# A change to a kernel

A Trainium2 kernel in raw Bass. Each change is traced through the code before it is run; then its result is given, and at the end why.

## The kernel

This version passes the check below. Parts that the changes do not touch are left out, as marked.

~~~python
from contextlib import ExitStack
import concourse.bass as bass
from concourse import mybir
F32 = mybir.dt.float32
F16 = mybir.dt.float16
BF16 = mybir.dt.bfloat16
I32 = mybir.dt.int32
ALU = mybir.AluOpType
ACT = mybir.ActivationFunctionType
AX = mybir.AxisListType
P = 128
D = 512
KB = D // P
SEQ = 256
TILES = SEQ // P
GROUPS = 8
H = 4
TAPS = 4
FBLK = 14
XBC = 6
E = 4
R = 8
# ... lines 23 to 52 left out
class Chain:
    def __init__(self, eng, sem, per):
        self.eng, self.sem, self.per = eng, sem, per
    def group(self, g):
        self.g, self.k = g, 0
    def __call__(self, ins, wait=True):
        self.k += 1
        ins.then_inc(self.sem, 1)
# ... lines 61 to 64 left out
def build(nc, x, w_in, w_dt, w_out, w_gate, w_up, w_down, w_lin, w_gl, lora_b, cols, rows, ln_rows, out):
# ... lines 66 to 68 left out
    with ctx:
        def sb(name, shape, dt=F32):
            return ctx.enter_context(nc.sbuf_tensor(name, shape, dt))
# ... lines 72 to 74 left out
        def sem(name):
            if name not in made:
                made[name] = ctx.enter_context(nc.semaphore(name))
            return made[name]
# ... lines 79 to 95 left out
        tri = sb("tri", [P, P])
        below = sb("below", [P, P])
        ones = sb("ones", [P, P])
# ... lines 99 to 106 left out
        hn = sb("hn", [P, TILES, D])
        ht = sb("ht", [P, 2, KB, SEQ], F16)
        xbc = sb("xbc", [P, XBC, SEQ])
        sz = sb("silu_z", [P, H, SEQ])
# ... lines 111 to 113 left out
        s_a = sb("small_a", [P, 2, TILES])
        dts = sb("dts", [P, 6, TILES, H])
        a_t = sb("a_t", [P, TILES, H])
# ... lines 117 to 125 stand in the diff
        y_scales = sb("y_scales", [P, 3])
        y_top, y_scale, y_inv = [y_scales[:, n:n + 1] for n in range(3)]
        ss = sb("sumsq", [P, 2, TILES])
# ... lines 129 to 133 left out
        rows_1, rows_2, rows_3 = [t.bitcast(F16).rearrange("p (t s d) -> p t s d", t=TILES, s=2)
                                  for t in (ra[:].rearrange("p t h q -> p (t h q)"),
# ... lines 136 to 139 left out
        first_xw, first_ce = [act[:, 2 * m:2 * m + 2].rearrange("p r s q -> p (r s q)").bitcast(F32)
# ... lines 141 to 165 left out
        WA = [ps("wa0"), ps("wa1"), ps("wa2")]
        WC = ps("wc")
        T_IN, T_GATE, T_UP, T_DOWN, T_LIN, T_OUT = range(6)
# ... lines 169 to 200 left out
        def gram_of(t):
            bank, at = {T_IN: (0, 0), T_GATE: (0, 1), T_UP: (1, 1), T_DOWN: (0, 2), T_LIN: (1, 2), T_OUT: (0, 3)}[t]
            return ACC[bank][:, at * P:(at + 1) * P]
        def head(g):
            return g == 0
        def bank(g, n):
            return WA[n] if head(g) else WA[[2, 0, 1][n]]
        def in_bank(b):
# ... lines 209 to 216 stand in the diff
            return bank(g, [2, 0][j])
        def conv_in(g, c):
            if head(g) and c >= 2:
                return first_conv[:, c - 2]
            return in_bank(c // 2)[:, c % 2 * SEQ:(c % 2 + 1) * SEQ]
        def halved(g):
            return g >= 2
# ... lines 224 to 230 stand in the diff
            return g == GROUPS - 2
        def u_bank(g, j):
            return ACC[j] if alone(g) else WA[j] if held(g) else WC
        def h3_of(g):
            return hn if alone(g) else h3
# ... lines 236 to 241 stand in the diff
        wo_loaded = sem("wo_loaded")
        small_loaded, lora_loaded = sem("small_loaded"), sem("lora_loaded")
# ... lines 244 to 249 stand in the diff
                eng.wait_ge(s, g * per - per + k)
        block = ctx.enter_context(nc.Block())
        def steps(step):
# ... lines 253 to 256 left out
        def _(sp):
            def load_piece(n):
# ... lines 259 to 261 left out
                sp.dma_start(raw_of(n), v).then_inc(s_piece[n], 16)
            sp.dma_start(xa[:], x_g[0]).then_inc(x_loaded, 16)
            sp.dma_start(lnt[:, 0], ln_rows[:, 0:D].broadcast_to([P, D])).then_inc(ln1_loaded, 16)
            sp.dma_start(dt_raw, w_dt).then_inc(dt_loaded, 16)
            for n in IN:
                load_piece(n)
            sp.dma_start(rowt[:], rows.broadcast_to([P, 16])).then_inc(small_loaded, 16)
            sp.dma_start(colt[:], cols).then_inc(small_loaded, 16)
            load_piece(GATE[0])
            load_piece(UP[0])
            sp.dma_start(lnt[:, 1], ln_rows[:, D:2 * D].broadcast_to([P, D])).then_inc(ln2_loaded, 16)
            for n in range(UP[0] + 1, DOWN[0]):
                load_piece(n)
            sp.wait_ge(sem("h0_ready"), 2)
            sp.dma_start(xa[:], x_g[1]).then_inc(x_loaded, 16)
            sp.dma_start(wo, w_out.rearrange("k p n -> p k n")).then_inc(wo_loaded, 16)
            sp.dma_start(gl_raw, w_gl).then_inc(lora_loaded, 16)
            sp.dma_start(lora_raw, lora_b).then_inc(lora_loaded, 16)
            for n in range(DOWN[0], len(PIECES)):
                load_piece(n)
# ... lines 282 to 287 stand in the diff
            def a_t1(g):
                sp.wait_ge(sem("z_ps_ready"), g * 2)
                sp.wait_ge(sem("dt_ps_ready"), g)
                for j in range(TILES):
                    sp.wait_ge(sem("hn_split"), g * 2 + j - 1)
                    transposed(ht, rows_1, j, ht_loaded)
            def a_t2(g):
                prev(g - 1, FBLK, FBLK, sp, sem("gu_ready"))
                for j in range(TILES):
                    sp.wait_ge(sem("h2_split"), g * 2 + j - 1)
                    transposed(h2t[g % 2], rows_2, j, h2t_loaded)
            def c_x(g):
                if alone(g):
                    sp.wait_ge(sem("h0_ready"), g * 2 + 2)
                elif g > 0:
                    sp.wait_ge(sem("out_ready"), g * 2)
                if g == 0:
                    wait_split(sp, order)
                sp.dma_start(x1_of(g)[:], x_g[g]).then_inc(xc_loaded, 16)
            def c_t3(g):
                prev(g, 2, 2, sp, sem("u_ps_ready"))
                for j in range(TILES):
                    sp.wait_ge(sem("h3_split"), g * 2 + j + 1)
                    transposed(h3t, rows_3, j, h3t_loaded)
            def c_store(g):
                for j in range(TILES):
                    sp.wait_ge(sem("out_ready"), g * 2 + j + 1)
# ... lines 315 to 325 stand in the diff
                if b is not None and alone(b):
                    c_x(b)
                if c is not None:
                    c_store(c)
                if b is not None and not alone(b):
# ... lines 331 to 333 left out
            sp.wait_ge(stored, 16 * TILES * GROUPS)
        @block.gpsimd
        def _(pool):
            nc.gpsimd.memset(ident[:], 0.0).then_inc(masks_made, 1)
            nc.gpsimd.memset(tri[:], 1.0).then_inc(masks_made, 1)
            nc.gpsimd.memset(below[:], 1.0).then_inc(masks_made, 1)
            nc.gpsimd.memset(ones[:], 1.0).then_inc(masks_made, 1)
# ... lines 341 to 356 left out
            def inv_std(chain, dst, var, factor, shift, ready):
                chain(nc.gpsimd.tensor_scalar(dst, var, factor, shift, ALU.mult, ALU.add))
                nc.gpsimd.tensor_tensor(dst, dst, c_half[:, 0:dst.shape[1]], ALU.pow).then_inc(ready, 1)
            def a_norm(g):
                pool.wait_ge(sem("stats_a_ready"), g + 1)
                chain_n.group(g)
# ... lines 363 to 376 stand in the diff
                        .then_inc(sem("tdt_ready"), 1)
            def a_xd(g):
                pool.wait_ge(sem("o_ps_ready"), g * 2)
                pool.wait_ge(sem("xbc_ready"), g * 3 + 1)
                for h in range(H):
                    nc.gpsimd.tensor_scalar(y[:, h], xbc[:, 0], rowt[:, 4 + h:5 + h], None, ALU.mult)\
                        .then_inc(sem("xd_ready"), 1)
            def a_xw(g):
                pool.wait_ge(sem("w0_ready"), g + 1)
                pool.wait_ge(sem("tok_ready"), g + 1)
                prev(g, 2, 2, pool, sem("y_ps_ready"))
# ... lines 388 to 390 left out
            def a_ce(g):
                pool.wait_ge(sem("exp_ready"), g * 3 + 3)
# ... lines 393 to 409 left out
            def last_norm(n, j, scale):
                pool.wait_ge(sem("last_stats_ready"), 2 * n + j - 1)
                inv_std(chain_last, s_a[:, 0, j:j + 1], mv_a[:, j, 1:2], 1.0 / scale ** 2, EPS / scale ** 2,
                        sem("last_rstd_ready"))
            def step(a, b, c):
                if c is not None and alone(c):
                    return
                if c is not None:
                    chain_c.group(c)
                    norm_c(c, 1, 1.0)
                if b is not None:
# ... lines 421 to 431 stand in the diff
                        a_norm(a + 1)
                    a_rms(a)
                if c is not None and not held(c):
# ... lines 435 to 459 left out
        def _(eng):
            chain_a = Chain(eng, sem("act_a"), 2)
            def prep_a():
                eng.wait_ge(small_loaded, 32)
                nc.scalar.activation(neg_a[:], rowt[:, 0:4], ACT.Exp).then_inc(sem("exp_a_log"), 1)
            def small_hi(t):
                raw, w = (dt_raw, dt_w) if t == T_IN else (gl_raw, gl_w)
                eng.wait_ge(sem("small_scaled"), 1 + (t == T_LIN))
                nc.scalar.activation(w[:, 0], raw, ACT.Copy).then_inc(sem("small_hi"), 1)
# ... lines 469 to 476 left out
            def prepare(f):
# ... lines 478 to 481 left out
                if f >= 12:
                    eng.wait_ge(sem("o_ps_ready"), 4)
                    for k in range(2 * f - 24, 2 * f - 22):
                        eng.wait_ge(sem("out_split"), k)
                        nc.scalar.activation(woh[:, k, 0], wo[:, k], ACT.Copy, scale=sv[:, T_OUT:T_OUT + 1])\
                            .then_inc(sem("out_hi"), 1)
            def a_t1(g):
                for b in range(2):
                    eng.wait_ge(sem("ht_ps_ready"), b + 1)
                    nc.scalar.activation(ht[:, 0, 2 * b:2 * b + 2].rearrange("p k s -> p (k s)"),
# ... lines 492 to 498 stand in the diff
                    eng.wait_ge(sem("centered"), g * 2 + j + 1)
                    nc.scalar.activation(rows_1[:, j, 0], centered(g)[:, j], ACT.Copy, scale=s_a[:, 1, j:j + 1])\
                        .then_inc(sem("hn_hi"), 1)
            def a_conv(g, b):
                eng.wait_ge(sem("xbc_ps_ready"), g * 3 + b + 1)
                src = in_bank(b)
# ... lines 505 to 511 stand in the diff
                    prev(g - 1, 32, 32, eng, h2t_loaded)
                for m in range(2):
                    c = 2 * b + m
                    nc.scalar.activation(xbc[:, c], src[:, m * SEQ:(m + 1) * SEQ], ACT.Identity,
                                         bias=conv_b[:, c:c + 1],
                                         scale=cw[:, c * TAPS + TAPS - 1:c * TAPS + TAPS])\
                        .then_inc(sem("tap_ready"), 1)
                if head(g) and b > 0:
                    nc.scalar.activation(first_conv[:, 2 * b - 2:2 * b],
                                         src[:].rearrange("p (m s) -> p m s", m=2), ACT.Copy)\
                        .then_inc(sem("conv_in_ready"), 1)
            def a_silu(g, b):
                eng.wait_ge(sem("conv_ready"), g * XBC + 2 * b + 2)
                nc.scalar.activation(xbc[:, 2 * b:2 * b + 2], xbc[:, 2 * b:2 * b + 2], ACT.Silu)\
                    .then_inc(sem("xbc_ready"), 1)
            def a_z(g, b):
                eng.wait_ge(sem("z_ps_ready"), g * 2 + b + 1)
                prev(g, 2, 2, eng, sem("y_ready"))
                nc.scalar.activation(sz[:, 2 * b:2 * b + 2], z_bank(g, b)[:].rearrange("p (m s) -> p m s", m=2),
                                     ACT.Silu, scale=inv_in).then_inc(sem("sz_ready"), 1)
            def first_xd():
                for h in range(H):
                    nc.scalar.activation(y[:, h], xbc[:, 0], ACT.Copy, scale=rowt[:, 4 + h:5 + h])\
                        .then_inc(sem("xd_ready"), 1)
            def a_dt(g):
                eng.wait_ge(sem("dtv_ready"), g + 1)
                chain_a(nc.scalar.activation(dts[:, 1], dts[:, 0], ACT.Abs))
                chain_a(nc.scalar.activation(dts[:, 2], dts[:, 1], ACT.Exp, scale=-1.0))
                nc.scalar.activation(dts[:, 3], dts[:, 2], ACT.Ln, bias=1.0).then_inc(sem("log_ready"), 1)
            def a_tok(g):
                eng.wait_ge(sem("tok_ps_ready"), g + 1)
                prev(g, 2, 2, eng, sem("y_ps_ready"))
# ... lines 544 to 557 stand in the diff
                    .then_inc(sem("state_ready"), 1)
            def a_y_hi(g):
                if not halved(g):
                    return
                eng.wait_ge(sem("y_scale_ready"), g - 1)
                for j in range(TILES):
                    q = slice(j * P, j * P + P)
                    nc.scalar.activation(y_halves[:, 0, :, q], y[:, :, q], ACT.Copy, scale=y_scale)\
# ... lines 566 to 576 left out
            def a_t2(g):
                for b in range(2):
                    eng.wait_ge(sem("h2t_ps_ready"), b + 1)
                    nc.scalar.activation(h2t[0][:, 0, 2 * b:2 * b + 2].rearrange("p k s -> p (k s)"),
                                         GU[b][:], ACT.Copy).then_inc(sem("h2t_hi"), 1)
            def b_silu(g, f):
# ... lines 583 to 585 left out
                else:
                    prev(g, FBLK, FBLK - 1 + f, eng, sem("act_ready"))
                nc.scalar.activation(sg[:, f % 2], GU[f % 2][:, 0:SEQ], ACT.Silu, scale=inv_gate)\
                    .then_inc(sem("sg_ready"), 1)
            def b_hi(g, f):
# ... lines 591 to 593 left out
                else:
                    prev(g, FBLK, last_in_slot(f) + 1, eng, sem("down_done"))
                nc.scalar.activation(act[:, slot(f), 0], sg[:, f % 2], ACT.Copy)\
                    .then_inc(sem("act_hi"), 1)
            def c_hi3(g):
                for j in range(TILES):
                    eng.wait_ge(sem("h3_ready"), g * 2 + j + 1)
                    nc.scalar.activation(rows_3[:, j, 0], h3[:, j], ACT.Copy).then_inc(sem("h3_hi"), 1)
            def last_t3(j):
                eng.wait_ge(sem("last_t3_ps_ready"), j + 1)
                eng.wait_ge(sem("u_ps_ready"), LAST * 2)
                nc.scalar.activation(h3t[:, 0, :, j * P:(j + 1) * P], T3_LAST[j][:].rearrange("p (k q) -> p k q", k=KB),
                                     ACT.Copy).then_inc(sem("last_t3_hi"), 1)
            def c_zt(g):
# ... lines 608 to 610 left out
                prev(g, 2, 2, eng, sem("u_ps_ready"))
                nc.scalar.activation(zt.rearrange("p s q -> p (s q)"), WC[:].bitcast(BF16)[:, 0:2 * SEQ], ACT.Copy)\
                    .then_inc(sem("zt_ready"), 1)
            def c_u(g, j):
                eng.wait_ge(sem("u_ps_ready"), g * 2 + j + 1)
# ... lines 616 to 623 stand in the diff
            C_AT = {4: lambda g: c_hi3(g), 7: lambda g: c_zt(g),
                    10: lambda g: held(g) or c_u(g, 0), 11: lambda g: held(g) or c_u(g, 1)}
            def last():
# ... lines 627 to 688 left out
        def _(dve):
# ... lines 690 to 757 left out
            def prep_small(t, part):
# ... lines 759 to 762 left out
                else:
                    dve.wait_ge(sem("small_hi"), 1 + n)
                    nc.vector.tensor_tensor(w[:, 1], raw, w[:, 0], ALU.subtract).then_inc(small_split, 1)
# ... lines 766 to 775 left out
            def lower_halves(units):
                for u in units:
                    t = matrix_of[u]
                    dve.wait_ge(sem("hi_done"), u + 1)
                    nc.vector.scalar_tensor_tensor(Wh[:, u, 1], W[:, u + SHIFT], sv[:, t:t + 1], Wh[:, u, 0],
                                                   ALU.mult, ALU.subtract).then_inc(split, 1)
            def prepare(f):
# ... lines 783 to 787 left out
                if f >= 12:
                    for k in range(2 * f - 24, 2 * f - 22):
                        dve.wait_ge(sem("out_hi"), k + 1)
                        nc.vector.scalar_tensor_tensor(woh[:, k, 1], wo[:, k], sv[:, T_OUT:T_OUT + 1], woh[:, k, 0],
                                                       ALU.mult, ALU.subtract).then_inc(sem("out_split"), 1)
                if f == 13:
                    prep_lora()
            def stats(chain, src, st, mv, done):
                for j in range(TILES):
                    chain(nc.vector.bn_stats(st[:, j], src[:, j]), wait=j == TILES - 1)
                chain(nc.vector.bn_aggr(mv[:, 0], st[:, 0]), wait=False)
                nc.vector.bn_aggr(mv[:, 1], st[:, 1]).then_inc(done, 1)
            def a_stats(g):
                dve.wait_ge(x_loaded, g * 16 + 16)
                prev(g, 1, 1, dve, sem("rstd_a_ready"))
                chain_stats.group(g)
                stats(chain_stats, xa, stats_a, mv_a, sem("stats_a_ready"))
            def first_norm():
                dve.wait_ge(sem("stats_a_ready"), 1)
                for j in range(TILES):
                    nc.vector.scalar_tensor_tensor(hn[:, j], xa[:, j], mv_a[:, j, 0:1], lnt[:, 0],
                                                   ALU.subtract, ALU.mult).then_inc(sem("centered"), 1)
# ... lines 810 to 814 left out
            def a_center(g):
                dve.wait_ge(sem("stats_a_ready"), g + 1)
                for j in range(TILES):
                    nc.vector.scalar_tensor_tensor(centered(g)[:, j], xa[:, j], mv_a[:, j, 0:1], lnt[:, 0],
                                                   ALU.subtract, ALU.mult).then_inc(sem("centered"), 1)
            def a_h0(g):
                dve.wait_ge(sem("rstd_a_ready"), g + 1)
                prev(g, 1, 1, dve, sem("h1b_ready"))
                for j in range(TILES):
                    nc.vector.tensor_scalar(h01[:, j], xa[:, j], mv_a[:, j, 0:1], s_a[:, 0, j:j + 1],
                                            ALU.subtract, ALU.mult).then_inc(sem("h0_ready"), 1)
            def a_t1(g):
                for b in range(2):
                    dve.wait_ge(sem("ht_hi"), b + 1)
                    nc.vector.tensor_tensor(ht[:, 1, 2 * b:2 * b + 2].rearrange("p k s -> p (k s)"), WA[b][:],
                                            ht[:, 0, 2 * b:2 * b + 2].rearrange("p k s -> p (k s)"),
                                            ALU.subtract).then_inc(sem("ht_ready"), 1)
            def a_lo1(g):
                for j in range(TILES):
                    dve.wait_ge(sem("hn_hi"), g * 2 + j - 1)
                    nc.vector.scalar_tensor_tensor(rows_1[:, j, 1], centered(g)[:, j], s_a[:, 1, j:j + 1], rows_1[:, j, 0],
                                                   ALU.mult, ALU.subtract).then_inc(sem("hn_split"), 1)
            def a_conv(g, b):
                dve.wait_ge(sem("tap_ready"), g * XBC + 2 * b + 2)
                if head(g) and b > 0:
                    dve.wait_ge(sem("conv_in_ready"), b)
                for k in range(TAPS - 1):
                    late = TAPS - 1 - k
                    for m in range(2):
                        c = 2 * b + m
                        ins = nc.vector.scalar_tensor_tensor(
                            xbc[:, c, late:], conv_in(g, c)[:, 0:SEQ - late], cw[:, c * TAPS + k:c * TAPS + k + 1],
                            xbc[:, c, late:], ALU.mult, ALU.add)
                        if k == TAPS - 2:
                            ins.then_inc(sem("conv_ready"), 1)
                        elif m == 1:
                            chain_a(ins)
                        else:
                            ins.then_inc(sem("conv_part"), 1)
                    if k < TAPS - 2:
                        dve.wait_ge(sem("conv_part"), g * 6 + b * 2 + k + 1)
            def a_dtv(g):
                dve.wait_ge(sem("dt_ps_ready"), g + 1)
                nc.vector.scalar_tensor_tensor(
                    dts[:, 0], WC[:, 0:TILES * H].rearrange("p (t h) -> p t h", h=H), inv_dt,
                    rowt[:, 8:12].unsqueeze(1).broadcast_to([P, TILES, H]), ALU.mult, ALU.add)\
                    .then_inc(sem("dtv_ready"), 1)
            def a_dt(g):
                dve.wait_ge(sem("log_ready"), g + 1)
                v, e, log, t, s = dts[:, 0], dts[:, 2], dts[:, 3], dts[:, 1], dts[:, 5]
                chain_a(nc.vector.tensor_scalar(t, e, 0.2, -0.25, ALU.mult, ALU.add))
                for c in (0.0, 1.0 / 3, -0.5, 1.0):
                    if c:
                        chain_a(nc.vector.scalar_tensor_tensor(t, t, c, e, ALU.add, ALU.mult))
                    else:
                        chain_a(nc.vector.tensor_tensor(t, t, e, ALU.mult))
                chain_a(nc.vector.tensor_tensor(t, t, log, ALU.subtract))
                chain_a(nc.vector.scalar_tensor_tensor(s, e, SERIES, t, ALU.is_lt, ALU.mult))
                chain_a(nc.vector.tensor_tensor(s, s, log, ALU.add))
                chain_a(nc.vector.scalar_tensor_tensor(dts[:, 4], v, 0.0, s, ALU.max, ALU.add))
                nc.vector.tensor_tensor(a_t[:], dts[:, 4], neg_a[:].unsqueeze(1).broadcast_to([P, TILES, H]),
                                        ALU.mult).then_inc(sem("a_ready"), 1)
            def flat(t):
                return t.rearrange("p h q -> p (h q)")
# ... lines 879 to 886 stand in the diff
                    dve.wait_ge(sem("w0_ready"), g + 1)
            def a_att(g, j):
                dve.wait_ge(sem("att_ps_ready"), g * 2 + j + 1)
                nc.vector.tensor_tensor(flat(dec[:, j]), flat(dec[:, j]), att_bank(g, j)[:], ALU.mult)\
                    .then_inc(sem("attw_ready"), 1)
            def a_y(g, j):
                dve.wait_ge(sem("y_ps_ready"), g * 2 + j + 1)
                dve.wait_ge(sem("xd_ready"), g * 4 + 4)
                dve.wait_ge(sem("sz_ready"), g * 2 + 2)
                q = slice(j * P, j * P + P)
                chain_a(nc.vector.tensor_tensor(y[:, :, q], bank(g, j)[:].rearrange("p (h q) -> p h q", h=H),
                                                y[:, :, q], ALU.add))
                nc.vector.tensor_tensor(y[:, :, q], y[:, :, q], sz[:, :, q], ALU.mult)\
                    .then_inc(sem("y_ready"), 1)
# ... lines 901 to 922 left out
            def a_y_lo(g):
                if not halved(g):
                    return
                for j in range(TILES):
                    q = slice(j * P, j * P + P)
                    dve.wait_ge(sem("y_hi"), g * 2 + j - 3)
                    nc.vector.scalar_tensor_tensor(y_halves[:, 1, :, q], y[:, :, q], y_scale, y_halves[:, 0, :, q],
                                                   ALU.mult, ALU.subtract).then_inc(sem("y_split"), 1)
            def a_h1(g, j):
                dve.wait_ge(sem("o_ps_ready"), g * 2 + j + 1)
                if halved(g):
                    ins = nc.vector.scalar_tensor_tensor(h01[:, j], o_bank(g, j)[:], y_inv, h01[:, j], ALU.mult, ALU.add)
                else:
                    ins = nc.vector.tensor_tensor(h01[:, j], o_bank(g, j)[:], h01[:, j], ALU.add)
                ins.then_inc(sem("h1_ready"), 1)
# ... lines 938 to 947 left out
            def a_lo2(g):
                for j in range(TILES):
                    dve.wait_ge(sem("h2_hi"), g * 2 + j - 1)
                    nc.vector.scalar_tensor_tensor(rows_2[:, j, 1], hn[:, j], ss[:, 1, j:j + 1], rows_2[:, j, 0],
                                                   ALU.mult, ALU.subtract).then_inc(sem("h2_split"), 1)
            def a_t2(g):
                for b in range(2):
                    dve.wait_ge(sem("h2t_hi"), b + 1)
                    nc.vector.tensor_tensor(h2t[0][:, 1, 2 * b:2 * b + 2].rearrange("p k s -> p (k s)"), GU[b][:],
                                            h2t[0][:, 0, 2 * b:2 * b + 2].rearrange("p k s -> p (k s)"),
                                            ALU.subtract).then_inc(sem("h2t_ready"), 1)
# ... lines 959 to 977 left out
            def c_stats1(g):
                dve.wait_ge(sem("mlp_ready"), g * 2 + 2)
                prev(g, 3, 3, dve, sem("rstd_c_ready"))
                stats(chain_c, mlp, stats_c, mv_c, sem("stats_c_ready"))
            def c_norm(g, n, src, dst, ready):
                dve.wait_ge(sem("rstd_c_ready"), g * 3 + n)
                for j in range(TILES):
                    nc.vector.tensor_scalar(dst[:, j], src[:, j], mv_c[:, j, 0:1], s_c[:, j:j + 1],
                                            ALU.subtract, ALU.mult).then_inc(ready, 1)
# ... lines 987 to 1006 left out
            def last_center(n, j, src, ready):
                dve.wait_ge(sem("last_rstd_ready"), 2 * n + j - 1)
                nc.vector.tensor_scalar(hn[:, j], src[:, j], mv_a[:, j, 0:1], s_a[:, 0, j:j + 1],
                                        ALU.subtract, ALU.mult).then_inc(ready, 1)
            def last_x1(j):
# ... lines 1012 to 1015 left out
                nc.vector.tensor_tensor(xa[:, j], xa[:, j], hn[:, j], ALU.add).then_inc(sem("last_x1_ready"), 1)
                dve.wait_ge(sem("last_x1_ready"), j + 1)
                last_stats(xa, j)
            def last_t3(j):
                dve.wait_ge(sem("last_t3_hi"), j + 1)
                nc.vector.tensor_tensor(h3t[:, 1, :, j * P:(j + 1) * P], T3_LAST[j][:].rearrange("p (k q) -> p k q", k=KB),
                                        h3t[:, 0, :, j * P:(j + 1) * P], ALU.subtract).then_inc(sem("last_t3_split"), 1)
            def last_out(j):
                last_center(3, j, hn, sem("last_n3_ready"))
                dve.wait_ge(sem("last_n3_ready"), j + 1)
                nc.vector.tensor_tensor(hn[:, j], hn[:, j], xa[:, j], ALU.add).then_inc(sem("out_ready"), 1)
            def c_route(g):
                dve.wait_ge(sem("lg_ps_ready"), g + 1)
                src = WC[:, 0:TILES * (E + E * R)].rearrange("p (t n) -> p t n", t=TILES)
# ... lines 1030 to 1032 left out
                nc.vector.tensor_copy(zs[:], src[:, :, E:]).then_inc(sem("zs_ready"), 1)
# ... lines 1034 to 1037 left out
                for e in range(1, E):
                    ins = nc.vector.tensor_tensor(seen[:, :, e:e + 1], seen[:, :, e - 1:e], eq[:, :, e:e + 1], ALU.max)
                    if e < E - 1:
                        chain_c(ins)
                    else:
                        ins.then_inc(sem("seen_ready"), 1)
# ... lines 1044 to 1054 left out
                prev(g, 1, 1, dve, sem("zt_ps_ready"))
                chain_c(nc.vector.tensor_copy(zp[:, :, 2:5], copies(zs[:], 3)))
                chain_c(nc.vector.tensor_tensor(zr[:], zs[:], zp[:, :, 2], ALU.subtract))
                chain_c(nc.vector.tensor_copy(zp[:, :, 0:2], copies(zr[:], 2)))
                nc.vector.tensor_tensor(zp[:, :, 5], zr[:], zp[:, :, 0], ALU.subtract)\
# ... lines 1060 to 1063 left out
            def c_out(g):
                c_norm(g, 3, h3, h3, sem("n3_ready"))
                for j in range(TILES):
# ... lines 1067 to 1074 stand in the diff
            NEXT_AT = {8: lambda g: a_stats(g), 9: lambda g: a_center(g), 11: lambda g: a_lo1(g)}
            C_AT = {0: lambda g: c_stats1(g), 1: lambda g: c_x1(g), 3: lambda g: c_stats2(g), 4: lambda g: (c_h3(g), c_lo3(g)),
                    6: lambda g: c_route(g), 12: lambda g: held(g) or c_stats3(g), 13: lambda g: held(g) or c_out(g)}
            def step(a, b, c):
                if c is not None and alone(c):
                    return
                if c is not None:
                    chain_c.group(c)
                if a is not None:
# ... lines 1084 to 1186 left out
        def _(pe):
            def mm(dst, left, right, start, stop):
                return nc.tensor.matmul(dst, left, right, start=start, stop=stop)
# ... lines 1190 to 1228 left out
            def a_t1(g):
                pe.wait_ge(sem("hn_ready"), 2)
                for b in range(2):
                    transposed(hn, WA[b], b, sem("ht_ps_ready"))
# ... lines 1233 to 1239 left out
            def a_in(g, b):
# ... lines 1241 to 1244 left out
                prev(g, 2, 2, pe, sem("h1_ready"))
                channels(g, (2 * b, 2 * b + 1), in_bank(b), sem("xbc_ps_ready"))
            def a_dt(g):
                if head(g):
                    pe.wait_ge(sem("ht_ready"), 2)
                    pe.wait_ge(small_split, 1)
                else:
                    pe.wait_ge(ht_loaded, g * 32)
                    prev(g - 2, 2, 2, pe, sem("u_ready"))
                for j in range(TILES):
                    last = split_product(WC[:, j * H:(j + 1) * H], [tokens(ht, k, j) for k in range(KB)],
                                         [[dt_w[:, s, k] for s in range(2)] for k in range(KB)])
                last.then_inc(sem("dt_ps_ready"), 1)
            def a_z(g, b):
                if not head(g):
                    pe.wait_ge(sem("conv_ready"), g * XBC + 2 * b + 2)
                channels(g, (6 + 2 * b, 7 + 2 * b), z_bank(g, b), sem("z_ps_ready"))
            def a_tok(g):
                pe.wait_ge(sem("xbc_ready"), g * 3 + 1)
                pe.wait_ge(sem("conv_ready"), g * XBC + (2 if head(g) else XBC))
                for n, (c, j) in enumerate([(0, 0), (0, 1), (1, 0)]):
                    last = nc.tensor.transpose(bank(g, 2)[:, n * P:(n + 1) * P], xbc[:, c, j * P:(j + 1) * P], ident[:])
# ... lines 1267 to 1289 stand in the diff
            def a_state(g):
                pe.wait_ge(sem("attw_ready"), g * 2 + 1)
                pe.wait_ge(sem("xw_ready"), g + 1)
                mm(bank(g, 2)[:], tok[:, 2], flat(xw_of(g)), True, True).then_inc(sem("st_ps_ready"), 1)
            def a_y(g, j):
                if j == 0:
                    if head(g):
                        pe.wait_ge(sem("attw_ready"), 1)
                    pe.wait_ge(sem("exp_ready"), g * 3 + 3)
                    mm(bank(g, 0)[:], tok[:, 0], flat(dec[:, 0]), True, True).then_inc(sem("y_ps_ready"), 1)
                else:
                    pe.wait_ge(sem("attw_ready"), g * 2 + 2)
                    pe.wait_ge(sem("state_ready"), g + 1)
                    pe.wait_ge(sem("ce_ready"), g + 1)
                    mm(bank(g, 1)[:], tok[:, 1], flat(dec[:, 1]), True, False)
                    for h in range(H):
                        last = mm(bank(g, 1)[:, h * P:(h + 1) * P], xw_of(g)[:, h], ce_of(g)[:, h], False, h == H - 1)
                    last.then_inc(sem("y_ps_ready"), 1)
            def a_y_spread(g):
                if not halved(g):
                    return
                pe.wait_ge(sem("y_diag_ready"), g - 1)
                mm(bank(g, 1)[:, 0:P], ones[:], y_diag, True, True).then_inc(sem("y_spread_ready"), 1)
            def a_o(g, j):
                if halved(g):
                    pe.wait_ge(sem("y_split"), g * 2 + j - 3)
                    if j == 0:
                        pe.wait_ge(sem("state_ready"), g + 1)
                        pe.wait_ge(sem("out_split"), KB)
                    split_product(o_bank(g, j)[:], [[y_halves[:, s, k, j * P:(j + 1) * P] for s in range(2)]
                                                    for k in range(KB)],
                                  [[woh[:, k, s] for s in range(2)] for k in range(KB)])\
                        .then_inc(sem("o_ps_ready"), 1)
                    return
                pe.wait_ge(sem("y_ready"), g * 2 + j + 1)
                if j == 0:
                    pe.wait_ge(sem("state_ready"), g + 1)
                for k in range(KB):
                    last = mm(o_bank(g, j)[:], y[:, k, j * P:(j + 1) * P], wo[:, k], k == 0, k == KB - 1)
                last.then_inc(sem("o_ps_ready"), 1)
            def a_t2(g):
                pe.wait_ge(sem("h2_ready"), 2)
                for b in range(2):
                    transposed(hn, GU[b], b, sem("h2t_ps_ready"))
            def b_gu(g, f):
# ... lines 1335 to 1340 left out
                else:
                    prev(g, FBLK, FBLK - 1 + f, pe, sem("prod_ready"))
# ... lines 1343 to 1352 left out
            def b_down(g, f):
                if f == 0:
                    prev(g, 2, 2, pe, sem("mlp_ready"))
# ... lines 1356 to 1365 left out
            def last_t3(j):
# ... lines 1367 to 1371 left out
                for k in range(KB):
                    last = nc.tensor.transpose(T3_LAST[j][:, k * P:(k + 1) * P], hn[:, j, k * P:(k + 1) * P], ident[:])
                last.then_inc(sem("last_t3_ps_ready"), 1)
            def c_logits(g):
                if not alone(g):
# ... lines 1377 to 1383 stand in the diff
                        pe.wait_ge(sem("last_t3_split"), j + 1)
                    last = split_product(WC[:, j * n:(j + 1) * n], [tokens(h3t, k, j) for k in range(KB)],
                                         [[gl_w[:, s, k] for s in range(2)] for k in range(KB)])
                last.then_inc(sem("lg_ps_ready"), 1)
            def c_zt(g):
                pe.wait_ge(sem("zm_ready"), g + 1)
                bank = WC[:].bitcast(BF16)
                for j in range(TILES):
                    q = slice(j * P, (j + 1) * P)
                    for n in range(2):
                        last = nc.tensor.transpose(bank[:, n * SEQ:(n + 1) * SEQ][:, q],
# ... lines 1395 to 1411 left out
            def last():
# ... lines 1413 to 1421 left out
                c_linear(LAST, 1, (2, 3))
                pe.wait_ge(sem("zt_ready"), GROUPS)
# ... lines 1424 to 1431 stand in the diff
            C_AT = {6: lambda g: c_logits(g), 7: lambda g: c_zt(g),
                    10: lambda g: held(g) or c_u(g, 0), 11: lambda g: held(g) or c_u(g, 1)}
            def step(a, b, c):
                if c is not None and alone(c):
                    return
                for f in range(FBLK):
# ... lines 1438 to 1441 left out
                    if b is not None:
# ... lines 1443 to 1456 left out
            def first():
# ... lines 1458 to 1463 left out
                a_in(0, 0)
                a_dt(0)
# ... lines 1466 to 1476 stand in the diff
                a_att(0, 1)
                grams(GATE[3], UP[3])
                a_y(0, 0)
                a_state(0)
                spread(1)
                a_y(0, 1)
                pe.wait_ge(wo_loaded, 16)
                a_o(0, 0)
# ... lines 1485 to 1535 left out
~~~

## The check

Each version is built for the chip and then run in the instruction-level simulator with its race detector on. The run must end, and the outputs must be finite and agree with the reference within bounds. A version can fail by a data race, a semaphore race, a deadlock, NaN or inf, wrong values, a read of memory that it has not written, or a refusal by the build. The simulator fills memory that was never written with NaN and refuses most reads of bytes that still belong to an earlier tile.

## Change 1, to the kernel above

~~~diff
--- before.py
+++ after.py
@@ -117,9 +117,10 @@
         ra = sb("ra", [P, TILES, H, P])
         dec = sb("dec", [P, TILES, H, P])
         w0 = sb("w0", [P, H])
+        cs_row = sb("cs_row", [TILES * H, P])
+        cs_col = sb("cs_col", [P, TILES, H])
         tdt = hn[:].rearrange("p t (h q) -> p t h q", h=H)
         xw = hn[:, 0].rearrange("p (h q) -> p h q", h=H)
-        ce = hn[:, 1].rearrange("p (h q) -> p h q", h=H)
         y = sb("y", [P, H, SEQ])
         y_halves = ra[:].rearrange("p t h q -> p (t h q)").bitcast(F16).rearrange("p (s h q) -> p s h q", s=2, h=H)
         y_diag = tok[:, 0]
@@ -209,8 +210,8 @@
             return WA[[2, 0, 1][b]]
         def z_bank(g, b):
             return GU[b] if head(g) else bank(g, b)
-        def dec_bank(g, n):
-            return bank(g, [0, 1, 0][n])
+        def dec_bank(n):
+            return WA[[0, 1, 0][n]]
         def att_bank(g, j):
             return bank(g, [2, 1][j])
         def o_bank(g, j):
@@ -224,7 +225,7 @@
         def xw_of(g):
             return first_xw if head(g) else xw
         def ce_of(g):
-            return first_ce if head(g) else ce
+            return first_ce if head(g) else ra[:, 1]
         def alone(g):
             return g == GROUPS - 1
         def held(g):
@@ -236,6 +237,7 @@
         def x1_of(g):
             return xa if alone(g) else x1
         T3_LAST = [WC, GU[0]]
+        cs_col_ps, cs_row_ps = WC[:, TILES * H:2 * TILES * H], WC[0:TILES * H, P:2 * P]
         LAST = GROUPS - 1
         split, small_split = sem("split"), sem("small_split")
         s_piece = [sem(f"piece{n}_loaded") for n in range(len(PIECES))]
@@ -244,6 +246,7 @@
         ln1_loaded, ln2_loaded, dt_loaded = sem("ln1_loaded"), sem("ln2_loaded"), sem("dt_loaded")
         x_loaded, xc_loaded, stored = sem("x_loaded"), sem("xc_loaded"), sem("stored")
         ht_loaded, h2t_loaded, h3t_loaded = sem("ht_loaded"), sem("h2t_loaded"), sem("h3t_loaded")
+        cs_loaded = sem("cs_loaded")
         masks_made = sem("masks_made")
         def prev(g, per, k, eng, s):
             if g > 0:
@@ -282,6 +285,10 @@
             def transposed(dst, rows, j, done):
                 sp.dma_start_transpose(dst[:, :, :, j * P:(j + 1) * P].rearrange("p s k q -> p (s k) q"),
                                        rows[:, j].rearrange("p s d -> p (s d)")).then_inc(done, 16)
+            def a_cs(g):
+                sp.wait_ge(sem("cs_row_ready"), g)
+                for n in range(TILES * H):
+                    sp.dma_start(ra[:, n // H, n % H], cs_row[n:n + 1].unsqueeze(1).broadcast_to([1, P, P])).then_inc(cs_loaded, 16)
             def a_x(g):
                 sp.wait_ge(sem("h0_ready"), g * 2)
                 sp.dma_start(xa[:], x_g[g]).then_inc(x_loaded, 16)
@@ -315,11 +322,12 @@
                     sp.dma_start(out_g[g, j], h3_of(g)[:, j]).then_inc(stored, 16)
             def step(a, b, c):
                 following = a is not None and a + 1 < GROUPS
-                if following:
-                    a_x(a + 1)
+                if a is not None:
+                    a_cs(a)
                 if c is not None and not alone(c):
                     c_t3(c)
                 if following:
+                    a_x(a + 1)
                     a_t1(a + 1)
                 if a is not None:
                     a_t2(a)
@@ -363,14 +371,20 @@
                 inv_std(chain_n, s_a[:, 1], mv_a[:, :, 1], 1.0 + EPS, EPS * EPS, sem("rstd2_a_ready"))
                 inv_std(chain_n, s_a[:, 0], mv_a[:, :, 1], 1.0, EPS, sem("rstd_a_ready"))
             def a_scan_in(g):
-                pool.wait_ge(sem("a_ready"), g + 1)
-                for j in range(TILES):
-                    if j == 0:
-                        prev(g, 3, 3, pool, sem("dec_ps_ready"))
+                pool.wait_ge(sem("a_ready"), 1)
+                for j in range(TILES):
                     nc.gpsimd.tensor_tensor(ra[:, j], tri[:].unsqueeze(1).broadcast_to([P, H, P]),
                                             a_t[:, j].unsqueeze(2).broadcast_to([P, H, P]), ALU.mult)\
                         .then_inc(sem("ra_ready"), 1)
+            def a_diff(g):
+                pool.wait_ge(sem("cs_col_ready"), g)
+                pool.wait_ge(cs_loaded, g * TILES * H * 16)
+                prev(g, 2, 2, pool, sem("y_ps_ready"))
+                for j in range(TILES):
+                    nc.gpsimd.tensor_tensor(dec[:, j], ra[:, j], cs_col[:, j].unsqueeze(2).broadcast_to([P, H, P]),
+                                            ALU.subtract).then_inc(sem("diff_ready"), 1)
             def a_tdt(g):
+                pool.wait_ge(sem("a_ready"), g + 1)
                 for j in range(TILES):
                     nc.gpsimd.tensor_tensor(tdt[:, j], tri[:].unsqueeze(1).broadcast_to([P, H, P]),
                                             dts[:, 4, j].unsqueeze(2).broadcast_to([P, H, P]), ALU.mult)\
@@ -421,11 +435,11 @@
                     b_copy(b)
                 if a is not None:
                     a_xd(a)
-                    a_scan_in(a)
                     a_tdt(a)
                 if c is not None:
                     norm_c(c, 2, ACT_SCALE)
                 if a is not None:
+                    a_diff(a)
                     a_xw(a)
                     a_ce(a)
                     if a + 1 < GROUPS:
@@ -492,7 +506,10 @@
                                          WA[b][:], ACT.Copy).then_inc(sem("ht_hi"), 1)
             def a_hi1(g):
                 eng.wait_ge(sem("rstd2_a_ready"), g + 1)
-                eng.wait_ge(sem("dec_ps_ready"), g * 3)
+                if head(g - 1):
+                    eng.wait_ge(sem("dec_ps_ready"), 3)
+                else:
+                    prev(g, 2, 2, eng, sem("y_ps_ready"))
                 if halved(g - 1):
                     eng.wait_ge(sem("o_ps_ready"), g * 2)
                 for j in range(TILES):
@@ -505,7 +522,6 @@
                 if head(g) and b == 0:
                     eng.wait_ge(sem("taps_scaled"), 1)
                 if b == 0:
-                    prev(g, 3, 3, eng, sem("dec_ps_ready"))
                     prev(g, 2, 2, eng, sem("att_ps_ready"))
                     prev(g, 1, 1, eng, sem("ce_ready"))
                     prev(g, 4, 4, eng, sem("xd_ready"))
@@ -544,14 +560,19 @@
                 nc.scalar.activation(tok[:].rearrange("p m s -> p (m s)"), bank(g, 2)[:, 0:3 * P], ACT.Copy)\
                     .then_inc(sem("tok_ready"), 1)
             def a_exp(g, n):
-                eng.wait_ge(sem("dec_ps_ready"), g * 3 + n + 1)
-                if n == 0:
-                    prev(g, 2, 2, eng, sem("y_ps_ready"))
-                if n == 2 and not head(g):
-                    eng.wait_ge(sem("decdt_ready"), g * 2 + 2)
-                dst = dec[:, n] if n < TILES else ce_of(g)
-                nc.scalar.activation(dst.rearrange("p h q -> p (h q)"), dec_bank(g, n)[:], ACT.Exp)\
-                    .then_inc(sem("exp_ready"), 1)
+                dst = (dec[:, n] if n < TILES else ce_of(g)).rearrange("p h q -> p (h q)")
+                if head(g):
+                    eng.wait_ge(sem("dec_ps_ready"), n + 1)
+                    src = dec_bank(n)[:]
+                else:
+                    eng.wait_ge(sem("diff_ready"), g * 2 + min(n, 1) - 1)
+                    src = dst
+                nc.scalar.activation(dst, src, ACT.Exp).then_inc(sem("exp_ready"), 1)
+            def a_cs(g):
+                eng.wait_ge(sem("cs_ps_ready"), g)
+                nc.scalar.activation(cs_row[:], cs_row_ps, ACT.Copy).then_inc(sem("cs_row_ready"), 1)
+                nc.scalar.activation(cs_col[:].rearrange("p t h -> p (t h)"), cs_col_ps, ACT.Copy)\
+                    .then_inc(sem("cs_col_ready"), 1)
             def a_state(g):
                 eng.wait_ge(sem("st_ps_ready"), g + 1)
                 nc.scalar.activation(xw_of(g).rearrange("p h q -> p (h q)"), bank(g, 2)[:], ACT.Copy)\
@@ -616,8 +637,8 @@
                 nc.scalar.activation(h3_of(g)[:, j], u_bank(g, j)[:], ACT.Copy, scale=inv_lin).then_inc(sem("u_ready"), 1)
             A_AT = {0: lambda g: (g == 1 and a_conv(g, 0), a_conv(g, 1)), 1: lambda g: (a_conv(g, 2), a_silu(g, 0)),
                     2: lambda g: (a_silu(g, 1), a_z(g, 0), a_dt(g)),
-                    3: lambda g: (a_silu(g, 2), a_z(g, 1)),
-                    4: lambda g: (a_tok(g), a_exp(g, 0), a_exp(g, 1)), 6: lambda g: (a_exp(g, 2), a_state(g)),
+                    3: lambda g: (a_silu(g, 2), a_z(g, 1), a_cs(g)), 4: lambda g: a_tok(g),
+                    5: lambda g: (a_exp(g, 0), a_exp(g, 1), a_exp(g, 2)), 6: lambda g: a_state(g),
                     8: lambda g: a_y_hi(g), 9: lambda g: a_sumsq(g, 0), 10: lambda g: a_sumsq(g, 1),
                     12: lambda g: a_hi2(g)}
             NEXT_AT = {11: lambda g: a_hi1(g), 13: lambda g: a_conv(g, 0)}
@@ -879,8 +900,12 @@
             def a_dec(g, j):
                 dve.wait_ge(sem("exp_ready"), g * 3 + j + 1)
                 dve.wait_ge(sem("tdt_ready"), g * 2 + j + 1)
-                nc.vector.tensor_tensor(flat(dec[:, j]), flat(dec[:, j]), flat(tdt[:, j]), ALU.mult)\
-                    .then_inc(sem("decdt_ready"), 1)
+                if head(g):
+                    ins = nc.vector.tensor_tensor(flat(dec[:, j]), flat(dec[:, j]), flat(tdt[:, j]), ALU.mult)
+                else:
+                    ins = nc.vector.scalar_tensor_tensor(flat(dec[:, j]), flat(dec[:, j]), 1.0, flat(tdt[:, j]),
+                                                         ALU.min, ALU.mult)
+                ins.then_inc(sem("decdt_ready"), 1)
                 dve.wait_ge(sem("decdt_ready"), g * 2 + j + 1)
                 if j == 0:
                     nc.vector.tensor_copy(w0[:], dec[:, 0, :, P - 1]).then_inc(sem("w0_ready"), 1)
@@ -1067,8 +1092,8 @@
                     dve.wait_ge(sem("n3_ready"), g * 2 + j + 1)
                     nc.vector.tensor_tensor(h3[:, j], h3[:, j], x1[:, j], ALU.add).then_inc(sem("out_ready"), 1)
             A_AT = {0: lambda g: a_conv(g, 0), 1: lambda g: (a_conv(g, 1), a_dtv(g)),
-                    2: lambda g: (a_conv(g, 2), a_dt(g)), 3: lambda g: a_h0(g),
-                    5: lambda g: (a_dec(g, 0), a_dec(g, 1), a_att(g, 0)), 6: lambda g: a_att(g, 1),
+                    2: lambda g: (a_conv(g, 2), a_dt(g)),
+                    5: lambda g: (a_dec(g, 0), a_dec(g, 1), a_att(g, 0)), 6: lambda g: (a_att(g, 1), a_h0(g)),
                     7: lambda g: (a_y(g, 0), a_y(g, 1), a_y_top(g)), 8: lambda g: (a_y_scale(g), a_y_lo(g)),
                     9: lambda g: a_h1(g, 0), 10: lambda g: a_h1(g, 1), 11: lambda g: a_weight(g),
                     12: lambda g: a_lo2(g)}
@@ -1267,23 +1292,24 @@
                 last.then_inc(sem("tok_ps_ready"), 1)
             def flat(t):
                 return t.rearrange("p h q -> p (h q)")
-            def a_dec(g, n):
-                if n < TILES:
-                    if head(g):
-                        pe.wait_ge(sem("conv_in_ready"), 1 + n)
-                    else:
-                        pe.wait_ge(sem("sz_ready"), g * 2 + n + 1)
-                    pe.wait_ge(sem("ra_ready"), g * 2 + n + 1)
-                else:
-                    pe.wait_ge(sem("exp_ready"), g * 3 + 1)
-                mm(dec_bank(g, n)[:], (below if n < TILES else ones)[:], flat(ra[:, min(n, 1)]), True, True)\
+            def a_dec(n):
+                pe.wait_ge(sem("exp_ready"), 1) if n == TILES else pe.wait_ge(sem("conv_in_ready"), 1 + n)
+                pe.wait_ge(sem("ra_ready"), min(n, 1) + 1)
+                mm(dec_bank(n)[:], (below if n < TILES else ones)[:], flat(ra[:, min(n, 1)]), True, True)\
                     .then_inc(sem("dec_ps_ready"), 1)
+            def a_cs(g):
+                pe.wait_ge(sem("a_ready"), g + 1)
+                a = a_t[:].rearrange("p t h -> p (t h)")
+                mm(cs_row_ps, a, tri[:], True, True)
+                mm(cs_col_ps, tri[:], a, True, True).then_inc(sem("cs_ps_ready"), 1)
             def a_att(g, j):
                 if j == 0:
                     pe.wait_ge(sem("tok_ready"), g + 1)
                     pe.wait_ge(sem("xbc_ready"), g * 3 + 3)
+                elif head(g):
+                    pe.wait_ge(sem("exp_ready"), 2)
                 else:
-                    pe.wait_ge(sem("exp_ready"), g * 3 + 2)
+                    pe.wait_ge(sem("sz_ready"), g * 2 + 2)
                 q = slice(j * P, j * P + P)
                 mm(att_bank(g, j)[:], xbc[:, 1, q], xbc[:, 2:6, q], True, True)\
                     .then_inc(sem("att_ps_ready"), 1)
@@ -1377,7 +1403,7 @@
                     pe.wait_ge(h3t_loaded, g * 32 + 32)
                     prev(g, 2, 2, pe, sem("u_ready"))
                 if g + 2 < GROUPS:
-                    pe.wait_ge(sem("dtv_ready"), g + 3)
+                    pe.wait_ge(sem("cs_col_ready"), g + 2)
                 n = E + E * R
                 for j in range(TILES):
                     if alone(g):
@@ -1424,8 +1450,8 @@
                 for j in range(TILES):
                     c_lora(LAST, j)
             A_AT = {0: lambda g: g > 1 and a_in(g, 1), 1: lambda g: (a_in(g, 2), a_dt(g)), 2: lambda g: a_z(g, 0),
-                    3: lambda g: a_z(g, 1), 4: lambda g: (a_tok(g), a_dec(g, 0), a_dec(g, 1)),
-                    5: lambda g: (a_att(g, 0), a_dec(g, 2)), 6: lambda g: (a_att(g, 1), a_state(g)),
+                    3: lambda g: (a_z(g, 1), a_cs(g)), 4: lambda g: a_tok(g),
+                    5: lambda g: a_att(g, 0), 6: lambda g: (a_att(g, 1), a_state(g)),
                     7: lambda g: (a_y(g, 0), a_y(g, 1)), 8: lambda g: a_y_spread(g), 9: lambda g: a_o(g, 0),
                     10: lambda g: a_o(g, 1)}
             NEXT_AT = {13: lambda g: a_in(g, 0)}
@@ -1466,11 +1492,11 @@
                 a_in(0, 1)
                 a_in(0, 2)
                 a_z(0, 0)
-                a_dec(0, 0)
-                a_dec(0, 1)
+                a_dec(0)
+                a_dec(1)
                 a_tok(0)
                 grams(GATE[1], UP[1])
-                a_dec(0, 2)
+                a_dec(2)
                 grams(GATE[2], UP[2])
                 a_z(0, 1)
                 a_att(0, 0)
~~~

### Trace

1. The hunks in order.
- Buffers: `cs_row` [8,128] and `cs_col` [128,2,4] are new; `ce` in `hn[:, 1]` goes.
- `dec_bank(n)` serves only the head; `ce_of(g)` becomes `ra[:, 1]`.
- `cs_col_ps` is WC columns 8..15; `cs_row_ps` is WC partitions 0..7, columns 128..255. `cs_loaded` is new.
- SP: `a_cs` issues eight broadcasts into `ra`; `a_x` moves behind `c_t3`.
- Pool: `a_scan_in` is head only, `a_diff` is new, `a_tdt` waits `a_ready`.
- ACT: `a_hi1` waits change, `a_conv` loses `dec_ps_ready`, `a_exp` is split, `a_cs` is new, the table moves.
- DVE: `min` with 1.0 in `a_dec`; `a_h0` moves from 3 to 6.
- PE: `a_dec` head only, new `a_cs`, `a_att` wait, `c_logits` wait, tables.

2. Is the algebra the same? Before, `below` against `tri*a` gave the sum of a over m<k<=q. Now `mm(cs_row_ps, a, tri[:])` gives [8,128] prefix sums by q, and `mm(cs_col_ps, tri[:], a)` gives [128,8] prefix sums by m. Row n=t*4+h goes to `ra[:, n // H, n % H]`: n=0 to (0,0), n=5 to (1,1), n=7 to (1,3). `a_diff` forms cs[q]-cs[m], equal to the old sum for q>=m. For q<m the value is positive, where the old one gave exp(0)=1. `ALU.min` with 1.0 restores 1, and `tdt` carries the `tri` zero. An infinity from exp would become 1 before that product. `ce` was ones against `ra[:,1]`, the prefix sum of tile 1; now it is exp of the broadcast row, the same number. Could exp overflow? a is negative and its size comes from inputs not printed, so an intermediate inf is possible, though it cannot reach an output.

3. WC. At g=1, PE `a_dt` writes columns 0..7, DVE reads them in `a_dtv`, and PE `a_cs` waits `a_ready` >= 2, incremented later on DVE through `log_ready` and `dtv_ready`. So no DVE read of the bank overlaps the new writes. Both matmuls have start True: the second clears bits in the bank, but the PSUM page says data remains, and nothing accumulates afterwards. The row matmul has no increment; matmuls complete in program order, so `cs_ps_ready` on the second covers it. ACT waits `cs_ps_ready` >= g, one count per group from 1, which agrees.

4. Who overwrites WC next? With c=g-2, `c_logits(c)` waits `cs_col_ready` >= c+2 = g: group 2 gives 2, group 7 gives 7. ACT writes `cs_row` first and `cs_col` second, in a strict FIFO, so both reads are over. At a=1 there is no c; the next writer is `a_dt(2)`. PE has by then passed `attw_ready`, which DVE gives after `exp_ready`, after `diff_ready`, after `cs_col_ready`. For g=3, `u_ready` >= 2 also covers `c_u(0)`. c=6 has no new wait, but group 7's y chain orders it.

5. `ra` before the broadcasts. It held `rows_1(g)`, read by the transposing DMA. PE `a_dt(g)` waited `ht_loaded` >= g*32 before the matmuls that lead to `cs_row_ready`; SP waits that at g. The old contents are free. SP's source is `cs_row[n:n+1]` as [1,128,128] with step 0 in dim 1, against a [128,128] destination. Elements agree, a source may repeat, and no later dim steps a partition. Whether the builder accepts the differing rank is not shown by the printed lines; the Trainium skill does not say.

6. `cs_loaded`: eight times 16 is 128 per group, and Pool waits g*128. Could another group's increments fill that count? Group g+1 issues only after `cs_row_ready` g+1, whose ACT instruction follows exps that waited `diff_ready` 2g, which follows the full 128g. That same chain protects `cs_row` and `cs_col` from being rewritten while read. Each wait takes a total of all DMAs issued so far, so no partial mixture meets it.

7. `diff_ready` values: g=1 waits 1, 2, 2; g=7 waits 13, 14, 14. Two increments per group from group 1 match. `a_exp(g,2)` works in place on `ra[:,1]` only after diff j=1 has read it. Pool's write of `dec` waits `y_ps_ready` >= 2g, hence PE's reads of group g-1 are over; the DVE `w0` read was passed by Pool's `w0_ready` wait. If `rows_2` lies in `dec` (its line is left out), ACT's `h2t_loaded` wait in `a_conv(g,0)` precedes `cs_col_ready` in any case.

8. `ra` after ce. PE reads `ce_of` in `a_y(g,1)`. `y_halves` is written after `y_scale_ready`, behind DVE's `y_ps_ready` wait. `a_hi1(g+1)` for a non-head predecessor waits `y_ps_ready` 2(g+1); for group 1 it waits `dec_ps_ready` 3, the head's last read of `ra`. `halved` adds `o_ps_ready`. All three successors are ordered.

9. PSUM banks, non-head: z0 in WA2, z1 in WA0, tok in WA1, att0 in WA1, att1 in WA0, state WA1, y0 WA2, y1 WA0. With the dec matmuls gone, does att1 meet an ACT read of z1? `pe.wait_ge(sem("sz_ready"), g * 2 + 2)` closes that. y0 waits exp 3g+3, behind both silus in ACT's FIFO. att0 waits `tok_ready`; state waits `attw_ready` 2g+1; y1 waits 2g+2. Head: dec0 WA0, dec1 WA1, dec2 WA0 after exp 1; att1 in WA1 waits exp 2; y0 in WA0 waits exp 3.

10. `a_t`: DVE rewrites it for g+1 only after `dt_ps_ready` g+2, which PE gives behind `a_cs(g)`. `hn`: `a_tdt(g)` lost the `dec_ps_ready` cover, yet `a_ready` g+1 comes after DVE's `lo2(g-1)`, which waited `h2_hi`; PE's transposes of group 0 precede `h2t_hi`. ACT's dropped `dec_ps_ready` in `a_conv` protected the transposes of `xbc`; `att_ps_ready` is later on PE, so it covers them. The dropped `decdt_ready` guarded `hn[:,1]`, which ce no longer uses.

11. Is there a cycle? In a step, DVE 2 gives `a_ready`, PE 3 gives cs, ACT 3 copies, SP broadcasts, Pool diffs, ACT 5 exps, DVE 5 decays. Pool's earlier `norm_c(c,2)` needs `c_stats2` on DVE 3, before DVE's wait at 5. SP's queue before `a_cs` holds only previous-step work. `c_t3` needs DVE and ACT 4. `a_x` now waits for `h0_ready` from DVE 6, and x is needed at DVE 8; `c_route` at DVE 6 needs `c_t3`, issued ahead of `a_x`. No loop closes.

12. Does moving `a_h0` disturb statistics? `a_stats(g+1)` is at 8 and waits `x_loaded`, issued after `h0_ready`. `s_a` is rewritten by `a_norm` after those statistics. `h01` is used at 9.

13. Operand legality: Pool touches SBUF only; ACT reads PSUM partitions 0..7 to SBUF 0..7; growth is 544 bytes a partition, and the total cannot be formed.

14. Weighing: no ordering fault was found. The riskiest new access is the broadcast DMA into `ra`, closed by the `ht_loaded` wait behind `cs_row_ready` and by Pool's `cs_loaded` wait. Remaining doubts are an intermediate inf from exp, the rank of the DMA source, and space. The forecast is that the version passes.

Verdict before the run: it passes the check (chance of passing: 76 in 100).

### Result

The version produced NaN or inf.

~~~text
NonfiniteError: dt.float32@dec_set:[[1024, 128], [1, 512]]_acted has 26284 nonfinite elements, 40.106201171875%
~~~

## Trying a fix

The message reports 26284 nonfinite values, 40.1% of 128 by 512, in an activation result in `dec`: one tile's four heads. The new `a_diff` line forms cs[q]-cs[m] with `ALU.subtract` for every q and m. Where q<m this is minus a sum of negative decays, hence positive. That is 4*128*127/2 = 32512 places, enough to hold all 26284; most evidently exceed about 88, where fp32 exp overflows. `a_exp` writes those infinities before DVE's `ALU.min` with 1.0 runs. Step 2 foresaw the infinity but dismissed it because it reaches no output; the check stops at the intermediate. A repair can cap the difference at 0 before `Exp`. Pool's subtraction can do that itself with a second operation. `ra[:, 1]` for ce holds only nonpositive sums, and the head uses masked sums.

~~~diff
--- before.py
+++ after.py
@@ -382,6 +382,7 @@
                 prev(g, 2, 2, pool, sem("y_ps_ready"))
                 for j in range(TILES):
-                    nc.gpsimd.tensor_tensor(dec[:, j], ra[:, j], cs_col[:, j].unsqueeze(2).broadcast_to([P, H, P]),
-                                            ALU.subtract).then_inc(sem("diff_ready"), 1)
+                    for h in range(H):
+                        nc.gpsimd.tensor_scalar(dec[:, j, h], ra[:, j, h], cs_col[:, j, h:h + 1], 0.0,
+                                                ALU.subtract, ALU.min).then_inc(sem("diff_ready"), 1)
             def a_tdt(g):
                 pool.wait_ge(sem("a_ready"), g + 1)
@@ -566,5 +567,5 @@
                     src = dec_bank(n)[:]
                 else:
-                    eng.wait_ge(sem("diff_ready"), g * 2 + min(n, 1) - 1)
+                    eng.wait_ge(sem("diff_ready"), (g - 1) * TILES * H + (min(n, 1) + 1) * H)
                     src = dst
                 nc.scalar.activation(dst, src, ACT.Exp).then_inc(sem("exp_ready"), 1)
~~~

Each exp input in `dec` is now at most 0, so its result lies between 0 and 1, and places with q<m give 1 as in the old kernel. `diff_ready` rises by eight per group; group 1 waits for 4, 8, 8 and group 7 for 52, 56, 56, which match. The new risks are Pool accepting a pointer scalar beside an immediate, and a race or rounding fault that the early stop hid. Neither appears likely from the printed lines. Chance of passing: 80 in 100.

The patched version passed the check.

The run confirms that no activation result is nonfinite any more and that Pool accepts a pointer scalar beside 0.0; the patched version was not run on a chip. The patch cures the fault at its source, with no added wait. It spends eight Pool instructions per group where two stood. `ALU.min` with 1.0 in `a_dec` is now redundant for non-head groups and could go. The run does not separate the two hunks.

## Why change 1 failed

The deciding rule comes from the stated check and from the failing run: a nonfinite activation result on the way fails a version even where no output would carry it. Before the change the `below` matmul against the `tri` product gave an exact zero for q<m and a sum of nonpositive terms elsewhere, so no input could push Exp above 1.

On a chip, by the code, the min would turn inf or a huge value into 1 before `tdt` multiplies it, so the output would likely be right (not run). The ScalarE page gives exp(+Inf) as +Inf and promises no fault.

The trace in hindsight. Step 2 went wrong in its weighing. It closed the danger with "though it cannot reach an output", which assumes that only outputs are judged, although the check lists "NaN or inf" among the failures without that limit. Step 14 repeated the inf as a remaining doubt and still forecast a pass.

The printed code pointed at the danger. `a_exp` writes `dst` with no clamp before it, and the new `ALU.min` stands in `a_dec`, after `exp_ready`. The input sizes are not printed, but the span was: prefix sums over P = 128 tokens, with `a_t` the product of `dts[:, 4]` and `neg_a`. The change removed a bound that had held for any input.

The doubt in step 5 about the rank of the broadcast source was unfounded: the failing version itself was built and ran as far as a non-head Exp, which comes after Pool's wait on `cs_loaded`. The doubt about space in step 13 fell with the same build. The orderings that the trace examined drew no report in the patched version, which keeps the order of those steps: beside the capped difference it changes only how `diff_ready` is counted.

To carry over. When a masked sum before an Exp is replaced by a difference of prefix sums, check the sign and size of the entries outside the mask at the Exp itself. A clamp placed after the Exp does not keep the intermediate finite.
